# Windowed-attention block with layer norms, recurrent gated feed-forwards and RWKV mixing

A Trainium2 kernel in raw Bass, and a series of changes to it. Each change is traced through the code, then its result is given.

The kernel keeps the residual `x` as 128 channels by 8 batches by 512 steps in SBUF, and runs four layer norms, one attention stage, two `ffn` stages and one `rwkv` stage over it, each with its own semaphores. The attention stage pipelines eight units of 64 slots: unit u produces logits with all engines and consumes those of unit u-1, which the sync engine wrote to `logit_dram` and reads back into `wpart` and `damage`. The consuming half runs the softmax, transposes the weights from `band` into `bandT`, multiplies them with `value`, projects with `cproj_u` and adds to `x`. Buffers with two slots are picked by parity, and counting semaphores order writers against readers across engines. In `ffn` each gate and each half of the time axis has its own PSUM bank in `zbank`.

## The inputs

The reference program's inputs, by name, type and shape:

~~~text
L0_attn_a_x: float32 [8, 512, 128]
L0_attn_a_W_disp: float32 [256, 128]
L0_attn_a_W_val: float32 [128, 128]
L0_attn_a_rel_pos_emb: float32 [64, 16]
L0_attn_a_strain_fused_w: float32 [32, 16]
L0_attn_a_strain_fused_b: float32 [32]
L0_attn_a_pos_proj_w: float32 [16, 16]
L0_attn_a_bond_out_w: float32 [1, 16]
L0_attn_a_damage_out_w: float32 [1, 16]
L0_attn_a_damage_out_b: float32 [1]
L0_attn_a_c_proj_w: float32 [128, 128]
L0_attn_b_time_decay: float32 [128]
L0_attn_b_time_first: float32 [128]
L0_attn_b_time_mix_k: float32 [1, 1, 128]
L0_attn_b_time_mix_v: float32 [1, 1, 128]
L0_attn_b_time_mix_r: float32 [1, 1, 128]
L0_attn_b_W_k: float32 [128, 128]
L0_attn_b_W_v: float32 [128, 128]
L0_attn_b_W_r: float32 [128, 128]
L0_attn_b_W_o: float32 [128, 128]
L0_ffn_wf: float32 [128, 128]
L0_ffn_uf: float32 [128, 128]
L0_ffn_bf: float32 [128]
L0_ffn_wi: float32 [128, 128]
L0_ffn_ui: float32 [128, 128]
L0_ffn_bi: float32 [128]
L0_ffn_wc: float32 [128, 128]
L0_ffn_uc: float32 [128, 128]
L0_ffn_bc: float32 [128]
L0_ffn_wo: float32 [128, 128]
L0_ffn_uo: float32 [128, 128]
L0_ffn_bo: float32 [128]
L0_ffn_in_c: float32 [128]
~~~

## The kernel

This version passes the check below.

~~~python
from contextlib import ExitStack
import concourse.bass as bass
from concourse import mybir
F32 = mybir.dt.float32
BF16 = mybir.dt.bfloat16
ALU = mybir.AluOpType
ACT = mybir.ActivationFunctionType
AX_X = mybir.AxisListType.X
C = 128
B, T = 8, 512
NH, HS, BD = 16, 8, 16
W = 64
HU, BU = 4, 4
NF = 2 * BD
HG, BG = NH // HU, B // BU
UNITS = HG * BG
LQ = 4
NQ = W // LQ
SLOTS = W
TC = T // W
PAD = W
TP = T + PAD
MASKED = -1.0e38
NEG_INF = -1.0e38
EPS = 1.0e-5
POOL_BATCHES = (1, 2, 2, 2)
NWIN = BU * TC
_COLS = [
    ("ident", 128), ("mean_w", 128), ("headmask", 128), ("fusedT", 128), ("disp", HG * 128),
    ("posT", 128), ("relT", W), ("place", LQ * 32), ("valT", 128),
    ("wf", 128), ("uf", 128), ("wi", 128), ("ui", 128), ("wc", 128), ("uc", 128), ("wo", 128), ("uo", 128),
    ("rk", 128), ("rv", 128), ("rr", 128), ("ro", 128),
    ("strain_b", 1), ("out_w", 1), ("damage_b", 1), ("eps", 1),
    ("bf", 1), ("bi", 1), ("bc", 1), ("bo", 1), ("c0", 1),
    ("td", 1), ("tf", 1), ("mk", 1), ("mv", 1), ("mr", 1),
    ("mask_place", 128), ("mask_rows", PAD + T),
]
COL, WIDTH = {}, 0
for _name, _n in _COLS:
    COL[_name] = (WIDTH, WIDTH + _n)
    WIDTH += _n
def program(nc, xT_dram, pack_dram, cp_dram, out_dram):
    logit_dram = nc.dram_tensor("logit_scratch", (UNITS, BU * 2 * HU, W, T), F32, kind="Internal").ap()
    value_dram = nc.dram_tensor("value_scratch", (UNITS, C, NWIN, HU * HS), F32, kind="Internal").ap()
    with ExitStack() as ctx:
        def sb(name, shape, dt=F32):
            return ctx.enter_context(nc.sbuf_tensor(name, shape, dt))
        def sem(name):
            return ctx.enter_context(nc.semaphore(name))
        x = sb("residual", [128, B, T])
        xn = sb("xn", [128, B, TP])
        pack = sb("weights", [128, WIDTH])
        table = sb("table", [128, BU, TP])
        diff = sb("diff", [128, 2, BU, T])
        gelu = sb("gelu", [128, 2, BU, T])
        band = sb("band", [128, 3 * W - 1, W])
        side = sb("side", [128, 2 * W * W])
        value = sb("value", [128, NWIN, HU * HS])
        stage = sb("stage", [128, 2, T])
        attn = sb("attn", [128, 2, T])
        comb = sb("comb", [128, HG, 128])
        comb_u = sb("comb_u", [128, 128])
        cproj_u = sb("cproj_u", [128, 128])
        blockW = sb("blockW", [HU * BD, 128])
        posb = sb("posb", [128, W])
        outw = sb("outw", [128, LQ, 32])
        half_db = sb("half_db", [128, 1])
        mask_sel = sb("mask_sel", [LQ, 128], BF16)
        mask_rows = sb("mask_rows", [LQ, PAD + T], BF16)
        stat = sb("stat", [128, 3, W])
        psum = ctx.enter_context(nc.psum_tensor("psum", [128, 8, 512], F32))
        self_ps = psum[:, 0:BU, :]
        logit_ps = psum[:, 4:6, :]
        turn_ps = psum[:, 6:8, :]
        damage = side[:, 0:W * W].rearrange("p (w i) -> p w i", w=W)
        bandT = side[:, :].rearrange("p (i r) -> p i r", r=128)
        wpart = band[:, W:2 * W, :]
        def col(name, rows=128):
            a, b = COL[name]
            return pack[0:rows, a:b]
        s_load = sem("inputs_loaded")
        s_setup_v = sem("setup_by_vector")
        s_setup_p = sem("setup_by_gpsimd")
        s_setup_t = sem("setup_by_tensor")
        def layer_norm(tag):
            mean_ps, var_ps = psum[:, 0:2, :], psum[:, 2:4, :]
            square, std = gelu[:, 0, 0:2, :], gelu[:, 0, 2:4, :]
            mean_done, centred = sem(tag + "_mean_done"), sem(tag + "_centred")
            squared, var_done = sem(tag + "_squared"), sem(tag + "_var_done")
            std_done, rstd_done, normed = sem(tag + "_std_done"), sem(tag + "_rstd_done"), sem(tag + "_normed")
            with nc.Block() as block:
                @block.tensor
                def _(pe):
                    def mean(b):
                        if b >= 2:
                            pe.wait_ge(centred, b - 1)
                        pe.matmul(mean_ps[:, b % 2, :], col("mean_w"), x[:, b, :],
                                  start=True, stop=True).then_inc(mean_done, 1)
                    def var(b):
                        pe.wait_ge(squared, b + 1)
                        if b >= 2:
                            pe.wait_ge(std_done, b - 1)
                        pe.matmul(var_ps[:, b % 2, :], col("mean_w"), square[:, b % 2, :],
                                  start=True, stop=True).then_inc(var_done, 1)
                    mean(0)
                    for b in range(1, B):
                        mean(b)
                        var(b - 1)
                    var(B - 1)
                @block.scalar
                def _(act):
                    def root(b):
                        act.wait_ge(var_done, b + 1)
                        if b >= 2:
                            act.wait_ge(normed, b - 1)
                        act.activation(std[:, b % 2, :], var_ps[:, b % 2, :], ACT.Sqrt,
                                       bias=col("eps")).then_inc(std_done, 1)
                    for b in range(B):
                        act.wait_ge(centred, b + 1)
                        if b >= 2:
                            act.wait_ge(var_done, b - 1)
                        act.activation(square[:, b % 2, :], xn[:, b, PAD:], ACT.Square).then_inc(squared, 1)
                        if b >= 1:
                            root(b - 1)
                    root(B - 1)
                @block.vector
                def _(dve):
                    def scale(b):
                        dve.wait_ge(std_done, b + 1)
                        dve.reciprocal(std[:, b % 2, :], std[:, b % 2, :]).then_inc(rstd_done, 1)
                        dve.wait_ge(rstd_done, b + 1)
                        dve.tensor_tensor(xn[:, b, PAD:], xn[:, b, PAD:], std[:, b % 2, :],
                                          ALU.mult).then_inc(normed, 1)
                    for b in range(B):
                        dve.wait_ge(mean_done, b + 1)
                        dve.tensor_tensor(xn[:, b, PAD:], x[:, b, :], mean_ps[:, b % 2, :],
                                          ALU.subtract).then_inc(centred, 1)
                        if b >= 2:
                            scale(b - 2)
                    scale(B - 2)
                    scale(B - 1)
                    dve.wait_ge(normed, B)
        with nc.Block() as block:
            @block.sync
            def _(sp):
                sp.dma_start(pack[:, :], pack_dram).then_inc(s_load, 16)
                sp.dma_start(x[:, :, :], xT_dram).then_inc(s_load, 16)
                sp.wait_ge(s_load, 32)
            @block.gpsimd
            def _(pool):
                pool.memset(band[:, :, :], 0.0).then_inc(s_setup_p, 1)
                pool.memset(xn[:, :, 0:PAD], 0.0).then_inc(s_setup_p, 1)
                pool.memset(table[:, :, 0:PAD], 0.0).then_inc(s_setup_p, 1)
                pool.wait_ge(s_setup_p, 3)
            @block.vector
            def _(dve):
                dve.wait_ge(s_load, 32)
                dve.tensor_tensor(blockW[:, :], col("fusedT", HU * BD), col("headmask", HU * BD),
                                  ALU.mult).then_inc(s_setup_v, 1)
                dve.tensor_scalar(outw[:, :, :].rearrange("p l m -> p (l m)"), col("place"), col("out_w"), None,
                                  ALU.mult).then_inc(s_setup_v, 1)
                dve.tensor_scalar(half_db[:, :], col("damage_b"), 0.5, None, ALU.mult).then_inc(s_setup_v, 1)
                dve.tensor_copy(mask_sel[:, :], col("mask_place", LQ)).then_inc(s_setup_v, 1)
                dve.tensor_copy(mask_rows[:, :], col("mask_rows", LQ)).then_inc(s_setup_v, 1)
                dve.wait_ge(s_setup_t, 1)
                dve.tensor_copy(comb[:, :, :].rearrange("p g m -> p (g m)"), psum[:, 4, :]).then_inc(s_setup_v, 1)
                dve.tensor_scalar(posb[:, :], psum[:, 5, 0:W], col("strain_b"), None,
                                  ALU.add).then_inc(s_setup_v, 1)
                dve.wait_ge(s_setup_v, 7)
            @block.tensor
            def _(pe):
                pe.wait_ge(s_load, 32)
                pe.wait_ge(s_setup_v, 1)
                a = COL["disp"][0]
                for g in range(HG):
                    pe.matmul(psum[:, 4, g * 128:(g + 1) * 128], pack[0:HU * BD, a + g * 128:a + (g + 1) * 128],
                              blockW[:, :], start=True, stop=True)
                pe.matmul(psum[:, 5, 0:W], col("posT", BD), col("relT", BD),
                          start=True, stop=True).then_inc(s_setup_t, 1)
        layer_norm("ln_attention")
        attention(nc, sem, dict(locals()))
        layer_norm("ln_ffn1")
        ffn(nc, sem, "ffn1", dict(locals()))
        layer_norm("ln_rwkv")
        rwkv(nc, sem, dict(locals()))
        layer_norm("ln_ffn2")
        ffn(nc, sem, "ffn2", dict(locals()))
        s_out = sem("output_stored")
        with nc.Block() as block:
            @block.sync
            def _(sp):
                sp.dma_start(out_dram, x[:, :, :]).then_inc(s_out, 16)
                sp.wait_ge(s_out, 16)
def attention(nc, sem, m):
    x, xn, table, diff, gelu, band, value = (m[k] for k in ("x", "xn", "table", "diff", "gelu", "band", "value"))
    stage, attn, comb, comb_u, cproj_u, posb, outw = (
        m[k] for k in ("stage", "attn", "comb", "comb_u", "cproj_u", "posb", "outw"))
    self_ps, logit_ps, turn_ps, damage, bandT, wpart, stat = (
        m[k] for k in ("self_ps", "logit_ps", "turn_ps", "damage", "bandT", "wpart", "stat"))
    mask_sel, mask_rows, half_db, col = m["mask_sel"], m["mask_rows"], m["half_db"], m["col"]
    logit_dram, value_dram, cp_dram = m["logit_dram"], m["value_dram"], m["cp_dram"]
    comb_ready = sem("comb_ready")
    self_ready = sem("self_ready")
    table_ready = sem("table_ready")
    diff_by_vector = sem("diff_by_vector")
    diff_by_gpsimd = sem("diff_by_gpsimd")
    gelu_done = sem("gelu_done")
    reduced = sem("reduced")
    staged = sem("staged")
    written = [sem("written_even"), sem("written_odd")]
    reread = sem("reread")
    tanh_done = sem("tanh_done")
    combined = sem("combined")
    maxed = sem("maxed")
    shifted = sem("shifted")
    exped = sem("exped")
    summed = sem("summed")
    recip_done = sem("recip_done")
    probs = sem("probs")
    turned = sem("turned")
    turned_out = sem("turned_out")
    weighted = sem("weighted")
    weighted_out = sem("weighted_out")
    projected = sem("projected")
    added = sem("added")
    unit_weights = sem("unit_weights")
    values_done = sem("values_done")
    values_out = sem("values_out")
    values_stored = [sem("values_stored_even"), sem("values_stored_odd")]
    ci = W // 4
    def chunk(t3, c):
        return t3[:, :, c * ci:(c + 1) * ci]
    vstage = m["side"][:, 0:1024].rearrange("p (k n) -> p k n", k=2)
    with nc.Block() as block:
        @block.tensor
        def _(pe):
            def unit(u, produce, consume, first=False):
                def turn(g):
                    pe.wait_ge(probs, 4 * (u - 1) + g // 4 + 1)
                    if g >= 2:
                        pe.wait_ge(turned_out, 16 * (u - 1) + g - 1)
                    for k in range(4):
                        i = 4 * g + k
                        mm = pe.transpose(turn_ps[:, g % 2, k * 128:(k + 1) * 128],
                                          band[:, W - 1 - i:3 * W - 1 - i, i], col("ident"))
                    mm.then_inc(turned, 1)
                def weigh(b):
                    pe.wait_ge(turned_out, 16 * u)
                    pe.wait_ge(unit_weights, 32 * u)
                    if b >= 2:
                        pe.wait_ge(added, 4 * (u - 1) + b - 1)
                    for tc in range(TC):
                        for h in range(HU):
                            r = (b * HU + h) * TC + tc
                            mm = pe.matmul(turn_ps[32 * h:32 * h + HS, b % 2, tc * W:(tc + 1) * W],
                                           value[:, b * TC + tc, h * HS:(h + 1) * HS],
                                           bandT[:, :, r], start=True, stop=True, tile_position=(0, 32 * h))
                    mm.then_inc(weighted, 1)
                def project(b):
                    pe.wait_ge(weighted_out, 4 * (u - 1) + b + 1)
                    pe.matmul(turn_ps[:, b % 2, :], cproj_u[:, :], attn[:, b % 2, :],
                              start=True, stop=True).then_inc(projected, 1)
                def values(g):
                    if g >= 2:
                        pe.wait_ge(values_out, g - 1)
                    for k in range(4):
                        b, tc = (4 * g + k) // TC, (4 * g + k) % TC
                        mm = pe.matmul(turn_ps[:, g % 2, k * 128:(k + 1) * 128],
                                       xn[:, b, tc * W:tc * W + 2 * W], col("valT"), start=True, stop=True)
                    mm.then_inc(values_done, 1)
                if produce:
                    if not first:
                        pe.wait_ge(diff_by_vector, SLOTS * u)
                    pe.wait_ge(comb_ready, u + 1)
                    for b in range(BU):
                        pe.matmul(self_ps[:, b, :], comb_u[:, :], xn[:, bass.ds((u // HG) * BU + b, 1), PAD:].rearrange("p a t -> p (a t)"),
                                  start=True, stop=True).then_inc(self_ready, 1)
                for s in range(SLOTS):
                    q, d, t0 = s // LQ, s % LQ, s // LQ * LQ
                    if produce:
                        pe.wait_ge(gelu_done, SLOTS * u + s + 1)
                        if d == 0:
                            if q >= 2 or not first:
                                pe.wait_ge(staged, NQ * u + q - 1)
                            pe.matmul(logit_ps[:, q % 2, :], mask_sel[:, :], mask_rows[:, PAD - t0:PAD - t0 + T],
                                      start=True, stop=False, skip_group_check=True)
                        for b in range(BU):
                            mm = pe.matmul(logit_ps[32 * b:32 * b + 32, q % 2, t0:], outw[:, d, :],
                                           gelu[:, s % 2, b, t0:], start=False, stop=(d == LQ - 1),
                                           tile_position=(0, 32 * b), skip_group_check=True)
                        mm.then_inc(reduced, 1)
                    if first and s >= 4 and s % 3 == 1 and s // 3 - 1 < 16:
                        values(s // 3 - 1)
                    if consume:
                        if 34 <= s < 50:
                            turn(s - 34)
                        if s in (51, 52, 56, 57):
                            weigh({51: 0, 52: 1, 56: 2, 57: 3}[s])
                        if s in (53, 54, 58, 59):
                            project({53: 0, 54: 1, 58: 2, 59: 3}[s])
            unit(0, True, False, first=True)
            with pe.Fori(1, UNITS) as u:
                unit(u, True, True)
            unit(UNITS, False, True)
        @block.scalar
        def _(act):
            def unit(u, produce, consume, first=False):
                if produce:
                    for b in range(2):
                        act.wait_ge(self_ready, 4 * u + b + 1)
                        if not first and b == 0:
                            act.wait_ge(diff_by_gpsimd, SLOTS * u)
                            act.wait_ge(diff_by_vector, SLOTS * u)
                        act.copy(table[:, b, PAD:], self_ps[:, b, :]).then_inc(table_ready, 1)
                for s in range(SLOTS):
                    t0 = s // LQ * LQ
                    if consume and 8 <= s < 12:
                        c = s - 8
                        act.wait_ge(reread, 16 * 2 * BU * HU * u)
                        act.activation(chunk(damage, c), chunk(damage, c), ACT.Tanh, bias=half_db[:, :],
                                       scale=0.5).then_inc(tanh_done, 1)
                    if consume and s == 24:
                        for k in range(2):
                            act.wait_ge(shifted, 4 * (u - 1) + 2 * k + 2)
                            h = wpart[:, :, 2 * k * ci:2 * (k + 1) * ci]
                            act.activation(h, h, ACT.Exp).then_inc(exped, 1)
                    if produce:
                        act.wait_ge(diff_by_vector, SLOTS * u + s + 1)
                        act.wait_ge(diff_by_gpsimd, SLOTS * u + s + 1)
                        if s >= 2 or not first:
                            act.wait_ge(reduced, SLOTS * u + s - 1)
                        act.activation(gelu[:, s % 2, :, t0:], diff[:, s % 2, :, t0:], ACT.Gelu,
                                       bias=posb[:, s:s + 1]).then_inc(gelu_done, 1)
            unit(0, True, False, first=True)
            with act.Fori(1, UNITS) as u:
                unit(u, True, True)
            unit(UNITS, False, True)
        @block.vector
        def _(dve):
            def unit(u, produce, consume, first=False):
                def stage_quad(q):
                    dve.wait_ge(reduced, SLOTS * u + LQ * (q + 1))
                    if q >= 2 or not first:
                        dve.wait_ge(written[q % 2], 16 * (NQ // 2 * u + (q // 2 if q >= 0 else -1)))
                    dve.tensor_copy(stage[:, q % 2, :], logit_ps[:, q % 2, :]).then_inc(staged, 1)
                def softmax(s):
                    c = s % 4
                    v = chunk(wpart, c)
                    mx, sm, rc = (stat[:, k, c * ci:(c + 1) * ci] for k in range(3))
                    if 12 <= s < 16:
                        dve.wait_ge(tanh_done, 4 * (u - 1) + c + 1)
                        dve.scalar_tensor_tensor(v, chunk(damage, c), -5.0, v, ALU.mult,
                                                 ALU.add).then_inc(combined, 1)
                    if 16 <= s < 20:
                        dve.wait_ge(combined, 4 * (u - 1) + c + 1)
                        dve.tensor_reduce(mx, v.rearrange("p w i -> p i w"), AX_X, ALU.max).then_inc(maxed, 1)
                    if 20 <= s < 24:
                        dve.wait_ge(maxed, 4 * (u - 1) + c + 1)
                        dve.tensor_tensor(v, v, mx.unsqueeze(1).broadcast_to([128, W, ci]),
                                          ALU.subtract).then_inc(shifted, 1)
                    if 28 <= s < 32:
                        dve.wait_ge(exped, 2 * (u - 1) + c // 2 + 1)
                        dve.tensor_reduce(sm, v.rearrange("p w i -> p i w"), AX_X, ALU.add).then_inc(summed, 1)
                        dve.wait_ge(summed, 4 * (u - 1) + c + 1)
                        dve.reciprocal(rc, sm).then_inc(recip_done, 1)
                def turn_out(g):
                    dve.wait_ge(turned, 16 * (u - 1) + g + 1)
                    dve.tensor_copy(bandT[:, 4 * g:4 * g + 4, :].rearrange("p i r -> p (i r)"),
                                    turn_ps[:, g % 2, :]).then_inc(turned_out, 1)
                def weigh_out(b):
                    dve.wait_ge(weighted, 4 * (u - 1) + b + 1)
                    dve.tensor_copy(attn[:, b % 2, :], turn_ps[:, b % 2, :]).then_inc(weighted_out, 1)
                def add(b):
                    dve.wait_ge(projected, 4 * (u - 1) + b + 1)
                    xb = x[:, bass.ds(((u - 1) // HG) * BU + b, 1), :].rearrange("p a t -> p (a t)")
                    dve.tensor_tensor(xb, xb, turn_ps[:, b % 2, :], ALU.add).then_inc(added, 1)
                def values_out_(g):
                    dve.wait_ge(values_done, g + 1)
                    if g >= 2:
                        dve.wait_ge(values_stored[g % 2], 16 * HG * (g // 2))
                    dve.tensor_copy(vstage[:, g % 2, :], turn_ps[:, g % 2, :]).then_inc(values_out, 1)
                if produce:
                    if first:
                        dve.tensor_copy(comb_u[:, :], comb[:, 0, :]).then_inc(comb_ready, 1)
                    for b in range(2, BU):
                        dve.wait_ge(self_ready, 4 * u + b + 1)
                        if not first and b == 2:
                            dve.wait_ge(diff_by_gpsimd, SLOTS * u)
                            dve.wait_ge(diff_by_vector, SLOTS * u)
                        dve.tensor_copy(table[:, b, PAD:], self_ps[:, b, :]).then_inc(table_ready, 1)
                    dve.wait_ge(table_ready, 4 * u + 4)
                for s in range(SLOTS):
                    q, d, t0 = s // LQ, s % LQ, s // LQ * LQ
                    if produce:
                        nb = BU - POOL_BATCHES[d]
                        if s >= 2 or not first:
                            dve.wait_ge(gelu_done, SLOTS * u + s - 1)
                        dve.tensor_tensor(diff[:, s % 2, 0:nb, t0:], table[:, 0:nb, PAD + t0 - s:TP - s],
                                          self_ps[:, 0:nb, t0:], ALU.subtract).then_inc(diff_by_vector, 1)
                        if d == 1 and (q > 0):
                            stage_quad(q - 1)
                    if d == 1 and q == 0 and consume:
                        stage_quad(-1)
                    if first and s >= 5 and s % 3 == 2 and s // 3 - 1 < 16:
                        values_out_(s // 3 - 1)
                    if produce and s == 48:
                        dve.tensor_copy(comb_u[:, :], comb[:, bass.ds((u + 1) % HG, 1), :].rearrange(
                            "p a m -> p (a m)")).then_inc(comb_ready, 1)
                    if consume:
                        softmax(s)
                        if 35 <= s < 51:
                            turn_out(s - 35)
                        if s in (52, 53, 57, 58):
                            weigh_out({52: 0, 53: 1, 57: 2, 58: 3}[s])
                        if s in (54, 55, 59, 60):
                            add({54: 0, 55: 1, 59: 2, 60: 3}[s])
            unit(0, True, False, first=True)
            with dve.Fori(1, UNITS) as u:
                unit(u, True, True)
            unit(UNITS, False, True)
            dve.wait_ge(added, 4 * UNITS)
        @block.gpsimd
        def _(pool):
            def unit(u, produce, consume, first=False):
                if produce:
                    pool.wait_ge(table_ready, 4 * u + 4)
                for s in range(SLOTS):
                    d, t0 = s % LQ, s // LQ * LQ
                    if produce:
                        nb = BU - POOL_BATCHES[d]
                        if s >= 2 or not first:
                            pool.wait_ge(gelu_done, SLOTS * u + s - 1)
                        pool.tensor_tensor(diff[:, s % 2, nb:, t0:], table[:, nb:, PAD + t0 - s:TP - s],
                                           table[:, nb:, PAD + t0:], ALU.subtract).then_inc(diff_by_gpsimd, 1)
                    if consume and 29 <= s < 33:
                        c = s - 29
                        v = chunk(wpart, c)
                        pool.wait_ge(recip_done, 4 * (u - 1) + c + 1)
                        pool.tensor_tensor(v, v, stat[:, 2, c * ci:(c + 1) * ci].unsqueeze(1).broadcast_to(
                            [128, W, ci]), ALU.mult).then_inc(probs, 1)
            unit(0, True, False, first=True)
            with pool.Fori(1, UNITS) as u:
                unit(u, True, True)
            unit(UNITS, False, True)
        @block.sync
        def _(sp):
            def unit(u, produce, consume, first=False):
                def write(q):
                    sp.wait_ge(staged, NQ * u + q + 1)
                    v, qq = (u, q) if q >= 0 else (u - 1, NQ - 1)
                    w0 = W - LQ * (qq + 1)
                    dst = logit_dram[bass.ds(v, 1), :, w0:w0 + LQ, :].rearrange("a r w t -> (a r) (w t)")
                    sp.dma_start(dst, stage[:, q % 2, :]).then_inc(written[q % 2], 16)
                def read():
                    sp.wait_ge(written[0], 16 * NQ // 2 * u)
                    sp.wait_ge(written[1], 16 * NQ // 2 * u)
                    for b in range(BU):
                        for kind, dst in ((0, wpart), (1, damage)):
                            for h in range(HU):
                                src = logit_dram[bass.ds(u - 1, 1), (b * 2 + kind) * HU + h, :, :].rearrange(
                                    "a w (c i) -> (a c) w i", i=W)
                                p = (b * HU + h) * TC
                                sp.dma_start(dst[p:p + TC, :, :], src).then_inc(reread, 16)
                def weights():
                    sp.dma_start(cproj_u[:, :], cp_dram[bass.ds((u - 1) % HG, 1), :, :].rearrange(
                        "a p m -> (a p) m")).then_inc(unit_weights, 16)
                    sp.dma_start(value[:, :, :], value_dram[bass.ds(u - 1, 1), :, :, :].rearrange(
                        "a p n d -> (a p) n d")).then_inc(unit_weights, 16)
                def store_values(g):
                    sp.wait_ge(values_out, g + 1)
                    bg, n0 = (4 * g) // NWIN, (4 * g) % NWIN
                    for hg in range(HG):
                        src = vstage[:, g % 2, :].rearrange("p (k n) -> p k n", k=4)[:, :, hg * 32:(hg + 1) * 32]
                        sp.dma_start(value_dram[bg * HG + hg, :, n0:n0 + 4, :], src).then_inc(
                            values_stored[g % 2], 16)
                for q in range(NQ):
                    if q > 0:
                        if produce:
                            write(q - 1)
                    elif consume:
                        write(-1)
                        read()
                        weights()
                    if first:
                        for g in range(16):
                            if (3 * (g + 1) + 2) // LQ == q:
                                store_values(g)
                if first:
                    for k in range(2):
                        sp.wait_ge(values_stored[k], 16 * HG * 8)
            unit(0, True, False, first=True)
            with sp.Fori(1, UNITS) as u:
                unit(u, True, True)
            unit(UNITS, False, True)
            for k in range(2):
                sp.wait_ge(written[k], 16 * NQ // 2 * UNITS)
def ffn(nc, sem, tag, m):
    x, xn, psum, col, band, side, pack = (m[k] for k in ("x", "xn", "psum", "col", "band", "side", "pack"))
    flat = band[:, :, :].rearrange("p a b -> p (a b)")
    HALF = T // 2
    state = flat[:, 0:2 * T].rearrange("p (k t) -> p k t", k=2)
    gates = flat[:, 2 * T:5 * T].rearrange("p (g t) -> p g t", g=3)
    prod = flat[:, 5 * T:7 * T].rearrange("p (g t) -> p g t", g=2)
    out = flat[:, 7 * T:9 * T].rearrange("p (k t) -> p k t", k=2)
    rec = flat[:, 9 * T:10 * T].rearrange("p (g m) -> p g m", g=4)
    bias = flat[:, 10 * T:10 * T + 4]
    ready = sem(tag + "_weights_ready")
    z = sem(tag + "_z")
    gated = sem(tag + "_gated")
    prods = sem(tag + "_products")
    stepped = sem(tag + "_stepped")
    fin = sem(tag + "_output_z")
    fin_act = sem(tag + "_output_tanh")
    fin_add = sem(tag + "_output_added")
    weights = (("wf", 0), ("wi", 1), ("wc", 2))
    zbank = [[psum[:, 3 * k + g, 0:HALF] for g in range(3)] for k in range(2)]
    with nc.Block() as block:
        @block.tensor
        def _(pe):
            pe.wait_ge(ready, 8)
            def inputs(b, k):
                if b:
                    pe.wait_ge(gated, 6 * (b - 1) + 3 * k + 3)
                for name, g in weights:
                    pe.matmul(zbank[k][g], col(name), xn[:, b, PAD + k * HALF:PAD + (k + 1) * HALF],
                              start=True, stop=False, skip_group_check=True)
            def recur(b, k):
                if b:
                    pe.wait_ge(stepped, 2 * (b - 1) + k + 1)
                for g in range(3):
                    pe.matmul(zbank[k][g], rec[:, g, :], state[:, b % 2, k * HALF:(k + 1) * HALF],
                              start=False, stop=True, skip_group_check=True).then_inc(z, 1)
            for k in range(2):
                inputs(0, k)
            for b in range(B):
                for k in range(2):
                    recur(b, k)
                    if b + 1 < B and k:
                        inputs(b + 1, 0)
                if b + 1 < B:
                    inputs(b + 1, 1)
            pe.wait_ge(stepped, 2 * B)
            for b in range(B):
                if b >= 2:
                    pe.wait_ge(fin_act, b - 1)
                pe.matmul(psum[:, 6 + b % 2, :], col("wo"), xn[:, b, PAD:], start=True, stop=False)
                pe.matmul(psum[:, 6 + b % 2, :], rec[:, 3, :], state[:, B % 2, :],
                          start=False, stop=True).then_inc(fin, 1)
        @block.scalar
        def _(act):
            act.wait_ge(ready, 8)
            for b in range(B):
                for k in range(2):
                    h = slice(k * HALF, (k + 1) * HALF)
                    for g in range(3):
                        act.wait_ge(z, 6 * b + 3 * k + g + 1)
                        if b:
                            act.wait_ge(prods, 4 * (b - 1) + 2 * k + 2)
                        act.activation(gates[:, g, h], zbank[k][g], ACT.Tanh,
                                       bias=bias[:, g:g + 1], scale=0.5 if g < 2 else 1.0).then_inc(gated, 1)
            for b in range(B):
                act.wait_ge(fin, b + 1)
                if b >= 2:
                    act.wait_ge(fin_add, b - 1)
                act.activation(out[:, b % 2, :], psum[:, 6 + b % 2, :], ACT.Tanh,
                               bias=col("bo")).then_inc(fin_act, 1)
        @block.vector
        def _(dve):
            for g, name in enumerate(("uf", "ui", "uc", "uo")):
                dve.tensor_scalar(rec[:, g, :], col(name), 0.5, None, ALU.mult).then_inc(ready, 1)
            dve.tensor_scalar(bias[:, 0:1], col("bf"), 0.5, None, ALU.mult).then_inc(ready, 1)
            dve.tensor_scalar(bias[:, 1:2], col("bi"), 0.5, None, ALU.mult).then_inc(ready, 1)
            dve.tensor_copy(bias[:, 2:3], col("bc")).then_inc(ready, 1)
            dve.tensor_scalar(state[:, 0, :], col("c0").broadcast_to([128, T]), 2.0, None,
                              ALU.mult).then_inc(ready, 1)
            dve.wait_ge(ready, 8)
            for b in range(B):
                for k in range(2):
                    h = slice(k * HALF, (k + 1) * HALF)
                    if b:
                        dve.wait_ge(stepped, 2 * (b - 1) + k + 1)
                    dve.wait_ge(gated, 6 * b + 3 * k + 1)
                    dve.scalar_tensor_tensor(prod[:, 0, h], gates[:, 0, h], 1.0, state[:, b % 2, h],
                                             ALU.add, ALU.mult).then_inc(prods, 1)
                    dve.wait_ge(gated, 6 * b + 3 * k + 3)
                    dve.scalar_tensor_tensor(prod[:, 1, h], gates[:, 1, h], 1.0, gates[:, 2, h],
                                             ALU.add, ALU.mult).then_inc(prods, 1)
                    dve.wait_ge(prods, 4 * b + 2 * k + 2)
                    dve.wait_ge(z, 6 * b + 3 * k + 3)
                    dve.scalar_tensor_tensor(state[:, (b + 1) % 2, h], prod[:, 0, h], 0.5, prod[:, 1, h],
                                             ALU.mult, ALU.add).then_inc(stepped, 1)
            for b in range(B):
                dve.wait_ge(fin_act, b + 1)
                dve.tensor_tensor(x[:, b, :], x[:, b, :], out[:, b % 2, :], ALU.add).then_inc(fin_add, 1)
            dve.wait_ge(fin_add, B)
def rwkv(nc, sem, m):
    x, xn, psum, col, band, side, diff, gelu = (
        m[k] for k in ("x", "xn", "psum", "col", "band", "side", "diff", "gelu"))
    flat = band[:, :, :].rearrange("p a b -> p (a b)")
    region = [flat[:, k * 528:(k + 1) * 528] for k in range(23)]
    region += [side[:, k * 528:(k + 1) * 528] for k in range(15)]
    free = iter(range(38))
    def two(width=T):
        a, b = region[next(free)], region[next(free)]
        return [a[:, 0:width], b[:, 0:width]]
    delta = two()
    mixed = {n: two() for n in "kvr"}
    mp = two(T + 1)
    aa, bb = two(T + 1), two(T + 1)
    e1b, e2b = two(), two()
    ev = two()
    p = two()
    e1, e2 = two(), two()
    num, den = two(), two()
    gate = two()
    init = sem("rwkv_init")
    deltas = sem("rwkv_delta")
    mixed_done = sem("rwkv_mixed")
    kvr = sem("rwkv_kvr")
    v_step = sem("rwkv_vector")
    exps = sem("rwkv_exps")
    wo_done = sem("rwkv_out")
    out_added = sem("rwkv_added")
    scan_args = sem("rwkv_scan_args")
    read_args = sem("rwkv_read_args")
    gated = sem("rwkv_gated")
    with nc.Block() as block:
        @block.tensor
        def _(pe):
            def out(b):
                pe.wait_ge(gated, b + 1)
                if b >= 2:
                    pe.wait_ge(out_added, b - 1)
                pe.matmul(psum[:, 6 + b % 2, :], col("ro"), num[b % 2], start=True, stop=True).then_inc(wo_done, 1)
            for b in range(B):
                for j, (n, w) in enumerate((("k", "rk"), ("v", "rv"), ("r", "rr"))):
                    pe.wait_ge(mixed_done, 3 * b + j + 1)
                    if b >= 2 and j == 0:
                        pe.wait_ge(gated, b - 1)
                    pe.matmul(psum[:, 3 * (b % 2) + j, :], col(w), mixed[n][b % 2],
                              start=True, stop=True).then_inc(kvr, 1)
                if b:
                    out(b - 1)
            out(B - 1)
        @block.scalar
        def _(act):
            for b in range(B):
                k = b % 2
                act.wait_ge(kvr, 3 * b + 3)
                if b >= 2:
                    act.wait_ge(gated, b - 1)
                act.activation(gate[k], psum[:, 3 * k + 2, :], ACT.Tanh, scale=0.5).then_inc(exps, 1)
                for j, t in enumerate((e1b, e2b)):
                    act.wait_ge(scan_args, 2 * b + j + 1)
                    act.activation(t[k], t[k], ACT.Exp).then_inc(exps, 1)
                for j, t in enumerate((e1, e2)):
                    act.wait_ge(read_args, 2 * b + j + 1)
                    act.activation(t[k], t[k], ACT.Exp).then_inc(exps, 1)
        @block.gpsimd
        def _(pool):
            for k in range(2):
                pool.memset(mp[k][:, 0:1], NEG_INF).then_inc(init, 1)
                pool.memset(aa[k][:, 0:1], 0.0).then_inc(init, 1)
                pool.memset(bb[k][:, 0:1], 0.0).then_inc(init, 1)
            for b in range(B):
                k = b % 2
                cur, prev = xn[:, b, PAD:], xn[:, b, PAD - 1:TP - 1]
                if b >= 2:
                    pool.wait_ge(mixed_done, 3 * (b - 1))
                pool.tensor_tensor(delta[k], cur, prev, ALU.subtract).then_inc(deltas, 1)
        @block.vector
        def _(dve):
            dve.wait_ge(init, 6)
            count = [0]
            def then(ins, *waits):
                count[0] += 1
                ins.then_inc(v_step, 1)
            def own():
                dve.wait_ge(v_step, count[0])
            def mix(b):
                k = b % 2
                prev = xn[:, b, PAD - 1:TP - 1]
                dve.wait_ge(deltas, b + 1)
                for j, (n, w) in enumerate((("k", "mk"), ("v", "mv"), ("r", "mr"))):
                    if b >= 2:
                        dve.wait_ge(kvr, 3 * (b - 2) + j + 1)
                    dve.scalar_tensor_tensor(mixed[n][k], delta[k], col(w), prev, ALU.mult,
                                             ALU.add).then_inc(mixed_done, 1)
            mix(0)
            for b in range(B):
                k = b % 2
                kk, vv = psum[:, 3 * k, :], psum[:, 3 * k + 1, :]
                if b + 1 < B:
                    mix(b + 1)
                dve.wait_ge(kvr, 3 * b + 3)
                if b >= 2:
                    dve.wait_ge(wo_done, b - 1)
                then(dve.tensor_tensor_scan(mp[k][:, 1:T + 1], col("td").broadcast_to([128, T]), kk, NEG_INF,
                                            ALU.add, ALU.max))
                own()
                before, after = mp[k][:, 0:T], mp[k][:, 1:T + 1]
                dve.scalar_tensor_tensor(e1b[k], before, col("td"), after, ALU.add,
                                         ALU.subtract).then_inc(scan_args, 1)
                dve.tensor_tensor(e2b[k], kk, after, ALU.subtract).then_inc(scan_args, 1)
                then(dve.scalar_tensor_tensor(p[k], kk, col("tf"), before, ALU.add, ALU.max))
                own()
                dve.tensor_tensor(e1[k], before, p[k], ALU.subtract).then_inc(read_args, 1)
                dve.scalar_tensor_tensor(e2[k], kk, col("tf"), p[k], ALU.add, ALU.subtract).then_inc(read_args, 1)
                dve.wait_ge(exps, 5 * b + 3)
                then(dve.tensor_tensor(ev[k], e2b[k], vv, ALU.mult))
                then(dve.tensor_tensor_scan(bb[k][:, 1:T + 1], e1b[k], e2b[k], 0.0, ALU.mult, ALU.add))
                own()
                then(dve.tensor_tensor_scan(aa[k][:, 1:T + 1], e1b[k], ev[k], 0.0, ALU.mult, ALU.add))
                dve.wait_ge(exps, 5 * b + 5)
                then(dve.tensor_tensor(den[k], e1[k], bb[k][:, 0:T], ALU.mult))
                own()
                then(dve.tensor_tensor(num[k], e1[k], aa[k][:, 0:T], ALU.mult))
                then(dve.scalar_tensor_tensor(den[k], e2[k], 1.0e-9, den[k], ALU.add, ALU.add))
                own()
                then(dve.tensor_tensor(e2[k], e2[k], vv, ALU.mult))
                then(dve.reciprocal(den[k], den[k]))
                own()
                then(dve.tensor_tensor(num[k], num[k], e2[k], ALU.add))
                own()
                then(dve.tensor_tensor(num[k], num[k], den[k], ALU.mult))
                then(dve.tensor_scalar(gate[k], gate[k], 0.5, 0.5, ALU.mult, ALU.add))
                own()
                dve.tensor_tensor(num[k], num[k], gate[k], ALU.mult).then_inc(gated, 1)
                if b:
                    dve.wait_ge(wo_done, b)
                    dve.tensor_tensor(x[:, b - 1, :], x[:, b - 1, :], psum[:, 6 + (b - 1) % 2, :],
                                      ALU.add).then_inc(out_added, 1)
            dve.wait_ge(wo_done, B)
            dve.tensor_tensor(x[:, B - 1, :], x[:, B - 1, :], psum[:, 6 + (B - 1) % 2, :],
                              ALU.add).then_inc(out_added, 1)
            dve.wait_ge(out_added, B)
def kernel(**inputs):
    import numpy as np
    import concourse.bacc as bacc
    from concourse.bass_utils import run_bass_kernel_spmd as run
    A = {k: np.asarray(v) for k, v in inputs.items()}
    a = {k[len("L0_attn_a_"):]: v for k, v in A.items() if k.startswith("L0_attn_a_")}
    r = {k[len("L0_attn_b_"):]: v for k, v in A.items() if k.startswith("L0_attn_b_")}
    f = {k[len("L0_ffn_"):]: v for k, v in A.items() if k.startswith("L0_ffn_")}
    headmask = np.kron(np.eye(HU, dtype=np.float32), np.ones((BD, NF), np.float32))
    place = np.zeros((HU, 2, BD, LQ, 2, HU, LQ), np.float32)
    for h in range(HU):
        for kind in range(2):
            for lag in range(LQ):
                place[h, kind, :, lag, kind, h, LQ - 1 - lag] = 1.0
    mask_place = np.zeros((LQ, BU, 2, HU, LQ), np.float32)
    mask_rows = np.zeros((LQ, PAD + T), np.float32)
    for w in range(LQ):
        mask_place[w, :, 0, :, w] = 1.0
        mask_rows[w, :PAD + LQ - 1 - w] = MASKED
    def columns(v, n=1):
        return np.tile(np.asarray(v).reshape(-1, 1), (n, 1))
    parts = {
        "ident": np.eye(128, dtype=np.float32),
        "mean_w": np.full((128, 128), 1.0 / C, np.float32),
        "headmask": headmask,
        "fusedT": np.tile(a["strain_fused_w"].T, (HU, HU)),
        "disp": a["W_disp"].reshape(HG, HU * BD, C).transpose(1, 0, 2).reshape(HU * BD, HG * C),
        "posT": np.tile(np.concatenate([a["pos_proj_w"].T, np.zeros((BD, BD), np.float32)], 1), (1, HU)),
        "relT": a["rel_pos_emb"][::-1].T,
        "place": place.reshape(128, LQ * 32),
        "valT": a["W_val"].T,
        "wf": f["wf"].T, "uf": f["uf"].T, "wi": f["wi"].T, "ui": f["ui"].T,
        "wc": f["wc"].T, "uc": f["uc"].T, "wo": f["wo"].T, "uo": f["uo"].T,
        "rk": r["W_k"].T, "rv": r["W_v"].T, "rr": r["W_r"].T, "ro": r["W_o"].T,
        "strain_b": columns(a["strain_fused_b"], HU),
        "out_w": columns(np.concatenate([a["bond_out_w"][0], a["damage_out_w"][0]]), HU),
        "damage_b": columns(a["damage_out_b"], 128),
        "eps": np.full((128, 1), EPS, np.float32),
        "bf": columns(f["bf"]), "bi": columns(f["bi"]), "bc": columns(f["bc"]), "bo": columns(f["bo"]),
        "c0": columns(f["in_c"]),
        "td": columns(r["time_decay"]), "tf": columns(r["time_first"]),
        "mk": columns(r["time_mix_k"]), "mv": columns(r["time_mix_v"]), "mr": columns(r["time_mix_r"]),
        "mask_place": mask_place.reshape(LQ, 128), "mask_rows": mask_rows,
    }
    pack = np.zeros((128, WIDTH), np.float32)
    for name, part in parts.items():
        lo, hi = COL[name]
        pack[:part.shape[0], lo:hi] = part
    cp = np.zeros((HG, HU, 32, C), np.float32)
    cp[:, :, :HS, :] = a["c_proj_w"].T.reshape(HG, HU, HS, C)
    xT = np.ascontiguousarray(a["x"].transpose(2, 0, 1))
    nc = bacc.Bacc("TRN2", target_bir_lowering=False, num_devices=1)
    arrays = {"xT": xT, "pack": pack, "cp": cp.reshape(HG, 128, C)}
    args = [nc.dram_tensor(k, v.shape, mybir.dt.from_np(v.dtype), kind="ExternalInput").ap()
            for k, v in arrays.items()]
    args.append(nc.dram_tensor("outT", (128, B, T), F32, kind="ExternalOutput").ap())
    program(nc, *args)
    res = run(nc, [arrays], core_ids=[0])
    return np.ascontiguousarray(res.results[0]["outT"].transpose(1, 2, 0))
~~~

## The check

Each version is built for the chip and then run in the instruction-level simulator with its race detector on. The run must end, and the outputs must be finite and agree with the reference within bounds. A version can fail by a data race (a PSUM bank conflict among them), a semaphore race, a deadlock, NaN or inf, wrong values, a read of memory that it has not written, or a refusal by the build. The simulator fills memory that was never written with NaN and refuses most reads of bytes that still belong to an earlier tile.

## Change 1, to the kernel above

~~~diff
--- before.py
+++ after.py
@@ -112,7 +112,7 @@
                     def root(b):
                         act.wait_ge(var_done, b + 1)
                         if b >= 2:
-                            act.wait_ge(normed, b - 1)
+                            act.wait_ge(rstd_done, b - 1)
                         act.activation(std[:, b % 2, :], var_ps[:, b % 2, :], ACT.Sqrt,
                                        bias=col("eps")).then_inc(std_done, 1)
                     for b in range(B):
@@ -239,6 +239,9 @@
                     pe.wait_ge(probs, 4 * (u - 1) + g // 4 + 1)
                     if g >= 2:
                         pe.wait_ge(turned_out, 16 * (u - 1) + g - 1)
+                    else:
+                        pe.wait_ge(added, 4 * (u - 1) + 0)
+                        pe.wait_ge(values_out, 16)
                     for k in range(4):
                         i = 4 * g + k
                         mm = pe.transpose(turn_ps[:, g % 2, k * 128:(k + 1) * 128],
@@ -365,6 +368,8 @@
                         dve.reciprocal(rc, sm).then_inc(recip_done, 1)
                 def turn_out(g):
                     dve.wait_ge(turned, 16 * (u - 1) + g + 1)
+                    if g == 0:
+                        dve.wait_ge(weighted, 4 * (u - 1))
                     dve.tensor_copy(bandT[:, 4 * g:4 * g + 4, :].rearrange("p i r -> p (i r)"),
                                     turn_ps[:, g % 2, :]).then_inc(turned_out, 1)
                 def weigh_out(b):
@@ -505,6 +510,7 @@
     rec = flat[:, 9 * T:10 * T].rearrange("p (g m) -> p g m", g=4)
     bias = flat[:, 10 * T:10 * T + 4]
     ready = sem(tag + "_weights_ready")
+    zx = sem(tag + "_z_input_part")
     z = sem(tag + "_z")
     gated = sem(tag + "_gated")
     prods = sem(tag + "_products")
@@ -513,32 +519,29 @@
     fin_act = sem(tag + "_output_tanh")
     fin_add = sem(tag + "_output_added")
     weights = (("wf", 0), ("wi", 1), ("wc", 2))
-    zbank = [[psum[:, 3 * k + g, 0:HALF] for g in range(3)] for k in range(2)]
     with nc.Block() as block:
         @block.tensor
         def _(pe):
             pe.wait_ge(ready, 8)
-            def inputs(b, k):
-                if b:
-                    pe.wait_ge(gated, 6 * (b - 1) + 3 * k + 3)
+            def inputs(b):
+                if b >= 2:
+                    pe.wait_ge(gated, 6 * (b - 1))
                 for name, g in weights:
-                    pe.matmul(zbank[k][g], col(name), xn[:, b, PAD + k * HALF:PAD + (k + 1) * HALF],
-                              start=True, stop=False, skip_group_check=True)
-            def recur(b, k):
-                if b:
-                    pe.wait_ge(stepped, 2 * (b - 1) + k + 1)
-                for g in range(3):
-                    pe.matmul(zbank[k][g], rec[:, g, :], state[:, b % 2, k * HALF:(k + 1) * HALF],
-                              start=False, stop=True, skip_group_check=True).then_inc(z, 1)
-            for k in range(2):
-                inputs(0, k)
-            for b in range(B):
+                    pe.matmul(psum[:, 3 * (b % 2) + g, :], col(name), xn[:, b, PAD:], start=True, stop=False,
+                              skip_group_check=True)
+            def recur(b):
                 for k in range(2):
-                    recur(b, k)
-                    if b + 1 < B and k:
-                        inputs(b + 1, 0)
+                    if b:
+                        pe.wait_ge(stepped, 2 * (b - 1) + k + 1)
+                    for g in range(3):
+                        pe.matmul(psum[:, 3 * (b % 2) + g, k * HALF:(k + 1) * HALF], rec[:, g, :],
+                                  state[:, b % 2, k * HALF:(k + 1) * HALF], start=False, stop=True,
+                                  skip_group_check=True).then_inc(z, 1)
+            inputs(0)
+            for b in range(B):
+                recur(b)
                 if b + 1 < B:
-                    inputs(b + 1, 1)
+                    inputs(b + 1)
             pe.wait_ge(stepped, 2 * B)
             for b in range(B):
                 if b >= 2:
@@ -556,7 +559,7 @@
                         act.wait_ge(z, 6 * b + 3 * k + g + 1)
                         if b:
                             act.wait_ge(prods, 4 * (b - 1) + 2 * k + 2)
-                        act.activation(gates[:, g, h], zbank[k][g], ACT.Tanh,
+                        act.activation(gates[:, g, h], psum[:, 3 * (b % 2) + g, h], ACT.Tanh,
                                        bias=bias[:, g:g + 1], scale=0.5 if g < 2 else 1.0).then_inc(gated, 1)
             for b in range(B):
                 act.wait_ge(fin, b + 1)
~~~

The change makes `root` in `layer_norm` wait on `rstd_done`, adds waits to `turn` and `turn_out`, declares `zx`, and puts both halves of each `ffn` gate in one PSUM bank chosen by batch parity. Two things are to be checked: whether each `std` slot is fully read before `Sqrt` rewrites it, and whether `recur` never writes a bank while `Tanh` reads it.

`std` has two slots inside `gelu`, picked by `b % 2`. In `scale(b)` VectorE first runs `dve.reciprocal` in place, which raises `rstd_done`, and then multiplies `xn` by `std`, which raises `normed`. The multiply is the slot's last read. ScalarE's `root(b)` rewrites the slot of batch b-2 after `act.wait_ge(rstd_done, b - 1)`.

Take `root(7)`, issued after the loop. It waits for `rstd_done` of 6, the reciprocal of batch 5. The multiply of batch 5 waits for that same 6, so one increment releases both the read and the write of slot 1. ScalarE's last `centred` count is 8, a subtraction that VectorE issues before `scale(5)`, and `var_done` of 8 descends from it. Nothing orders the multiply before the `Sqrt`: a data race on `std`.

`recur` holds a second fault. With b = 0 its k = 1 matmuls follow k = 0 without a wait, into the banks that `Tanh` reads after its first `z`. `layer_norm("ln_attention")` runs before `ffn`, so the race on `std` is met first.

Verdict: it fails with a data race.

Result: the version failed with a data race.

~~~text
RaceCondition: Single-core race (core 0)
WRITE(gelu) without proper synchronization with prior op READ(gelu) which is DVE instruction #27, but this WRITE is only synchronized with DVE instructions through #26.
Prior Instruction I-223 : DVE TensorTensor wait:S[ln_attention_rstd_done]>=6 out=[dt.float32@xn_set+2944:[[4608, 128], [1, 512]]] in=[dt.float32@xn_set+2944:[[4608, 128], [1, 512]], dt.float32@gelu_set+1536:[[4096, 128], [1, 512]]] op=AluOpType.mult  update:S[ln_attention_normed]++1
Current Instruction I-181 : ACT Activation wait:S[ln_attention_rstd_done]>=6 out=[dt.float32@gelu_set+1536:[[4096, 128], [1, 512]]] in=[dt.float32@psum_set+1536:[[4096, 128], [1, 512]], dt.float32@weights_set+3011:[[3726, 128], [1, 1]], 1, 0] func=ActivationFunctionType.Sqrt  update:S[ln_attention_std_done]++1
~~~

## Change 2, to the kernel above

~~~diff
--- before.py
+++ after.py
@@ -239,6 +239,9 @@
                     pe.wait_ge(probs, 4 * (u - 1) + g // 4 + 1)
                     if g >= 2:
                         pe.wait_ge(turned_out, 16 * (u - 1) + g - 1)
+                    else:
+                        pe.wait_ge(added, 4 * (u - 1) + 0)
+                        pe.wait_ge(values_out, 16)
                     for k in range(4):
                         i = 4 * g + k
                         mm = pe.transpose(turn_ps[:, g % 2, k * 128:(k + 1) * 128],
@@ -365,6 +368,8 @@
                         dve.reciprocal(rc, sm).then_inc(recip_done, 1)
                 def turn_out(g):
                     dve.wait_ge(turned, 16 * (u - 1) + g + 1)
+                    if g == 0:
+                        dve.wait_ge(weighted, 4 * (u - 1))
                     dve.tensor_copy(bandT[:, 4 * g:4 * g + 4, :].rearrange("p i r -> p (i r)"),
                                     turn_ps[:, g % 2, :]).then_inc(turned_out, 1)
                 def weigh_out(b):
@@ -505,6 +510,7 @@
     rec = flat[:, 9 * T:10 * T].rearrange("p (g m) -> p g m", g=4)
     bias = flat[:, 10 * T:10 * T + 4]
     ready = sem(tag + "_weights_ready")
+    zx = sem(tag + "_z_input_part")
     z = sem(tag + "_z")
     gated = sem(tag + "_gated")
     prods = sem(tag + "_products")
~~~

The change makes `turn` wait on `added` and `values_out` before its first two groups, makes `turn_out` wait on `weighted` before its first copy, and declares a semaphore `zx` in `ffn`. Two things are to be checked: whether the increments that these waits need are all issued without depending on the waiting instructions, and whether the semaphores, with `zx` declared once per `ffn` call, fit the core's supply.

`turn(0)` and `turn(1)` stand in slots 34 and 35 of consuming unit u. `added` rises four times per consuming unit, in VectorE slots 54, 55, 59 and 60, so units 1 to u-1 supply 4 * (u - 1). `values_out` rises 16 times in unit 0, in VectorE slots 5 to 50, and the first `turn` is in unit 1. `turn_out(0)` asks for `weighted` of 4 * (u - 1), which the four `weigh` calls of each unit up to u-1 supply; for u = 1 this is zero. All these increments belong to earlier units, and none of them needs the current unit's `turn` or `turn_out`, so no circle forms.

The program declares 4 setup semaphores, 7 in each of four layer norms, 30 in `attention`, 9 in each of two `ffn` calls, 11 in `rwkv` and one for the output. That is 92, against the 256 per core that the Trainium skill's architecture page gives. The tag makes both `zx` names distinct, and no instruction waits on them or raises them.

Verdict: it passes the check.

Result: the version passed the check.

## Change 3, on top of change 2

~~~diff
--- before.py
+++ after.py
@@ -368,8 +368,6 @@
                         dve.reciprocal(rc, sm).then_inc(recip_done, 1)
                 def turn_out(g):
                     dve.wait_ge(turned, 16 * (u - 1) + g + 1)
-                    if g == 0:
-                        dve.wait_ge(weighted, 4 * (u - 1))
                     dve.tensor_copy(bandT[:, 4 * g:4 * g + 4, :].rearrange("p i r -> p (i r)"),
                                     turn_ps[:, g % 2, :]).then_inc(turned_out, 1)
                 def weigh_out(b):
@@ -510,7 +508,6 @@
     rec = flat[:, 9 * T:10 * T].rearrange("p (g m) -> p g m", g=4)
     bias = flat[:, 10 * T:10 * T + 4]
     ready = sem(tag + "_weights_ready")
-    zx = sem(tag + "_z_input_part")
     z = sem(tag + "_z")
     gated = sem(tag + "_gated")
     prods = sem(tag + "_products")
~~~

The change removes the wait on `weighted` before the first copy of `turn_out`, and removes the declaration of `zx` in `ffn`. Two things are to be checked: whether the previous unit's `weigh` matmuls have finished reading `bandT` before `turn_out` writes it, and whether all reads of `damage`, which shares `side` with `bandT`, are complete before that write.

`bandT` is read by `weigh`, four calls per consuming unit, each raising `weighted` with its last matmul; TensorE's matmuls complete in program order. Units 1 to u-1 therefore end at 4 * (u - 1). `turn_out(0)` runs on VectorE in slot 35 of unit u. In slot 58 of unit u-1 the same engine ran `weigh_out(3)`, whose `dve.wait_ge(weighted, 4 * (u - 1) + b + 1)`, taken with that unit's index, asks for exactly 4 * (u - 1). VectorE has thus already waited for every earlier read of `bandT`, and for u = 1 there is none.

`damage` is the first 4096 columns of `side`. The `Tanh` of chunk c works in place and raises `tanh_done`; VectorE waits for it in slots 12 to 15, reads the chunk and raises `combined`. In slots 16 to 19 VectorE waits for `combined` up to 4 * u, so all four chunks are read before slot 35. The deleted `zx` had no user, so its removal leaves every ordering intact.

Verdict: it passes the check.

Result: the version passed the check.

## Change 4, on top of change 2

~~~diff
--- before.py
+++ after.py
@@ -467,6 +467,7 @@
                                 p = (b * HU + h) * TC
                                 sp.dma_start(dst[p:p + TC, :, :], src).then_inc(reread, 16)
                 def weights():
+                    sp.wait_ge(projected, batches_before)
                     sp.dma_start(cproj_u[:, :], cp_dram[bass.ds((u - 1) % HG, 1), :, :].rearrange(
                         "a p m -> (a p) m")).then_inc(unit_weights, 16)
                     sp.dma_start(value[:, :, :], value_dram[bass.ds(u - 1, 1), :, :, :].rearrange(
@@ -478,6 +479,9 @@
                         src = vstage[:, g % 2, :].rearrange("p (k n) -> p k n", k=4)[:, :, hg * 32:(hg + 1) * 32]
                         sp.dma_start(value_dram[bg * HG + hg, :, n0:n0 + 4, :], src).then_inc(
                             values_stored[g % 2], 16)
+                all_written, batches_before = 16 * NQ // 2 * u, 4 * (u - 1)
+                if produce and consume:
+                    all_written, batches_before = sp.snap(all_written), sp.snap(batches_before)
                 for q in range(NQ):
                     if q > 0:
                         if produce:
@@ -510,7 +514,6 @@
     rec = flat[:, 9 * T:10 * T].rearrange("p (g m) -> p g m", g=4)
     bias = flat[:, 10 * T:10 * T + 4]
     ready = sem(tag + "_weights_ready")
-    zx = sem(tag + "_z_input_part")
     z = sem(tag + "_z")
     gated = sem(tag + "_gated")
     prods = sem(tag + "_products")
~~~

The change makes `weights` wait until `projected` reaches `batches_before`, which is snapped inside the loop, and removes the declaration of `zx`. Two things are to be checked: whether that count covers the previous unit's last reads of `cproj_u` and `value`, and whether `batches_before` is bound in each call of `unit` and reached by `projected` without any later transfer from the sync engine.

`cproj_u` is read by `project` and `value` by `weigh`, four calls of each per consuming unit. Each `project` raises `projected` once, so units 1 to u-1 give 4 * (u - 1), which is `batches_before`. The last of these increments belongs to `project(3)` of unit u-1. That matmul reads `cproj_u`, and it waits for `weighted_out` of 4 * (u - 1), which `weigh_out(3)` raises only after `weighted` has reached the same count. Both buffers have been read out when the two DMAs of `weights` start.

`batches_before` is assigned ahead of the `for q` loop, and `weights` looks it up when called. `unit(0, True, False, first=True)` never calls it, the loop holds the snapped value of its own `u`, and `unit(UNITS, False, True)` holds 28. Before `weights`, `write(-1)` waits for `staged` of 16 * u. VectorE raises that in slot 1 of unit u, after `add(3)` of unit u-1 waited for `projected` of 4 * (u - 1). The count is already reached, being zero for u = 1, and no later transfer is needed.

Verdict: it passes the check.

Result: the version passed the check.

## Change 5, on top of change 2

~~~diff
--- before.py
+++ after.py
@@ -459,6 +459,8 @@
                 def read():
                     sp.wait_ge(written[0], 16 * NQ // 2 * u)
                     sp.wait_ge(written[1], 16 * NQ // 2 * u)
+                    sp.wait_ge(turned, 16 * (u - 1))
+                    sp.wait_ge(weighted, 4 * (u - 1))
                     for b in range(BU):
                         for kind, dst in ((0, wpart), (1, damage)):
                             for h in range(HU):
@@ -510,7 +512,6 @@
     rec = flat[:, 9 * T:10 * T].rearrange("p (g m) -> p g m", g=4)
     bias = flat[:, 10 * T:10 * T + 4]
     ready = sem(tag + "_weights_ready")
-    zx = sem(tag + "_z_input_part")
     z = sem(tag + "_z")
     gated = sem(tag + "_gated")
     prods = sem(tag + "_products")
~~~

The change makes `read` wait on `turned` and `weighted` before it loads `wpart` and `damage`, and removes the declaration of `zx`. Two things are to be checked: whether the two counts cover the previous unit's last transposes from `band` and last `weigh` reads of `bandT`, and whether both counts are reached without any transfer that the sync engine issues after `read`.

`wpart` is rows 64 to 127 of the 191 in `band`, which the transposes in `turn` read, and `damage` is the first half of `side`, which `weigh` reads as `bandT`. Sixteen groups of four transposes raise `turned` once each, so units 1 to u-1 end at 16 * (u - 1). Four `weigh` calls per unit take `weighted` to 4 * (u - 1). Each increment sits on the last matmul of its group, and TensorE's matmuls complete in program order. The two counts therefore cover every earlier transpose from `band` and every earlier `weigh` read of `bandT`.

Before `read`, the sync engine runs `write(-1)`, which waits for `staged` of 16 * u. VectorE raises that in slot 1 of unit u. By then it has passed, in unit u-1, `turn_out(15)`, which waits for `turned` of 16 * (u - 1), and `weigh_out(3)`, which waits for `weighted` of 4 * (u - 1). Both counts are reached before `read` begins, so neither wait depends on a transfer issued after it. For u = 1 both are zero.

Verdict: it passes the check.

Result: the version passed the check.

## Change 6, on top of change 2

~~~diff
--- before.py
+++ after.py
@@ -519,32 +519,29 @@
     fin_act = sem(tag + "_output_tanh")
     fin_add = sem(tag + "_output_added")
     weights = (("wf", 0), ("wi", 1), ("wc", 2))
-    zbank = [[psum[:, 3 * k + g, 0:HALF] for g in range(3)] for k in range(2)]
     with nc.Block() as block:
         @block.tensor
         def _(pe):
             pe.wait_ge(ready, 8)
-            def inputs(b, k):
-                if b:
-                    pe.wait_ge(gated, 6 * (b - 1) + 3 * k + 3)
+            def inputs(b):
+                if b >= 2:
+                    pe.wait_ge(gated, 6 * (b - 1))
                 for name, g in weights:
-                    pe.matmul(zbank[k][g], col(name), xn[:, b, PAD + k * HALF:PAD + (k + 1) * HALF],
-                              start=True, stop=False, skip_group_check=True)
-            def recur(b, k):
-                if b:
-                    pe.wait_ge(stepped, 2 * (b - 1) + k + 1)
-                for g in range(3):
-                    pe.matmul(zbank[k][g], rec[:, g, :], state[:, b % 2, k * HALF:(k + 1) * HALF],
-                              start=False, stop=True, skip_group_check=True).then_inc(z, 1)
-            for k in range(2):
-                inputs(0, k)
-            for b in range(B):
+                    pe.matmul(psum[:, 3 * (b % 2) + g, :], col(name), xn[:, b, PAD:], start=True, stop=False,
+                              skip_group_check=True)
+            def recur(b):
                 for k in range(2):
-                    recur(b, k)
-                    if b + 1 < B and k:
-                        inputs(b + 1, 0)
+                    if b:
+                        pe.wait_ge(stepped, 2 * (b - 1) + k + 1)
+                    for g in range(3):
+                        pe.matmul(psum[:, 3 * (b % 2) + g, k * HALF:(k + 1) * HALF], rec[:, g, :],
+                                  state[:, b % 2, k * HALF:(k + 1) * HALF], start=False, stop=True,
+                                  skip_group_check=True).then_inc(z, 1)
+            inputs(0)
+            for b in range(B):
+                recur(b)
                 if b + 1 < B:
-                    inputs(b + 1, 1)
+                    inputs(b + 1)
             pe.wait_ge(stepped, 2 * B)
             for b in range(B):
                 if b >= 2:
@@ -562,7 +559,7 @@
                         act.wait_ge(z, 6 * b + 3 * k + g + 1)
                         if b:
                             act.wait_ge(prods, 4 * (b - 1) + 2 * k + 2)
-                        act.activation(gates[:, g, h], zbank[k][g], ACT.Tanh,
+                        act.activation(gates[:, g, h], psum[:, 3 * (b % 2) + g, h], ACT.Tanh,
                                        bias=bias[:, g:g + 1], scale=0.5 if g < 2 else 1.0).then_inc(gated, 1)
             for b in range(B):
                 act.wait_ge(fin, b + 1)
~~~

The change gives each `ffn` gate one full PSUM bank chosen by batch parity, replacing the separate half-width banks of `zbank`, and issues `inputs` once per batch. Two things are to be checked: whether the wait on `gated` in `inputs` covers every earlier read of the banks it restarts, and whether `recur` never writes one half of a bank while `Tanh` reads the other.

`inputs(b)` restarts the full banks `3 * (b % 2) + g`, so batch b reuses the banks of batch b-2. Each batch raises `gated` six times, for two halves of three gates. `pe.wait_ge(gated, 6 * (b - 1))` asks for every `Tanh` of batches 0 to b-2, and batches 0 and 1 use separate banks 0 to 2 and 3 to 5. The restart therefore follows every earlier `Tanh` read of those banks.

`recur(0)` issues six matmuls without a wait, since `if b:` is false. The first writes columns 0:256 of bank 0 and raises `z` to 1; the fourth, with k = 1 and g = 0, writes columns 256:512 of the same bank. ScalarE's first `Tanh` reads columns 0:256 of bank 0 after `z` of 1. Of the six, that count covers the first only, so nothing orders the fourth against the read.

The Trainium skill's PSUM page states that two engines on one bank and quadrant collide even at disjoint columns, and both accesses span all 128 partitions. The unordered pair is a race on bank 0, and on a chip the read can return wrong data.

Verdict: it fails with a data race.

Result: the version failed with a data race.

~~~text
PsumBankConflict: PSUM bank conflict (core 0): Activation READ(psum) and the earlier PE WRITE(psum) both use PSUM bank 0, partitions 0-31, and nothing orders them: the earlier instruction is PE instruction #3884 and engine Activation is only synchronized with PE instructions through #3881. Two engines may not access one 2048-byte PSUM bank within the same 32-partition quadrant at the same time, reads included and whether or not their bytes overlap (here partitions 0-127 on PE and 0-127 on Activation): the bank is one single-ported RAM per partition and the hardware does not arbitrate. On trn2 the NEFF runs to completion and NRT reports TRAINIUM_NC_ERROR_TYPE_PSUM_COLLISION (NRT_EXEC_COMPLETED_WITH_ERR, code 1004), a colliding read can return corrupted data and a colliding Activation or DVE write is mostly dropped; measured for every pairing of a PE write, an Activation read or write and a DVE read or write in one block, clean across quadrants and across banks. Order the two with a semaphore wait, or put them on different banks. (neuron-cc's scheduler fences such pairs, in a pass concourse does not run; Tile serializes the accesses to each PSUM bank.)
[cut]
~~~
